# A change to a kernel

A Trainium2 kernel in raw Bass. Each change is traced through the code before it is run; then its result is given, and at the end why.

## The inputs

From the reference program:

~~~python
kernel_name = 'mk_decoder_preln_d1_seqx_r2_9893c3'
~~~

The reference program's inputs, by name, type and shape:

~~~text
x: float32 [8, 512, 512]
ctx_1024: float32 [8, 512, 512]
L0_attn_queries: float32 [4, 128, 512]
L0_attn_combiners: float32 [4, 512, 128]
L0_xattn_Wq: float32 [512, 512]
L0_xattn_bq: float32 [512]
L0_xattn_Wk: float32 [512, 512]
L0_xattn_bk: float32 [512]
L0_xattn_Wv: float32 [512, 512]
L0_xattn_bv: float32 [512]
L0_ffn_router_w: float32 [512, 16]
L0_ffn_router_b: float32 [16]
L0_ffn_w_gate: float32 [16, 512, 704]
L0_ffn_w_up: float32 [16, 512, 704]
L0_ffn_w_down: float32 [16, 704, 512]
L0_ffn_sw_gate: float32 [512, 704]
L0_ffn_sw_up: float32 [512, 704]
L0_ffn_sw_down: float32 [704, 512]
~~~

## The kernel

This version passes the check below. Parts that the changes do not touch are left out, as marked.

~~~python
from contextlib import ExitStack
import concourse.bass as bass
from concourse import mybir
F32 = mybir.dt.float32
F32R = mybir.dt.float32r
BF16 = mybir.dt.bfloat16
I32 = mybir.dt.int32
U32 = mybir.dt.uint32
ALU = mybir.AluOpType
ACT = mybir.ActivationFunctionType
AX_X = mybir.AxisListType.X
P = 128
B, S, D = 8, 512, 512
NT = S // P
NC = D // P
H = NC
N = B * S
E, K, F = 16, 2, 704
CAP = -(-5 * N * K // (4 * E))
ET = CAP // P
NSLOT = E * ET
FC = -(-F // P)
FH = F - (FC - 1) * P
GU = 2 * (FC - 1) + 1
WC = GU + FC
PAD = CAP
EPS = 1e-5
SCALE = float(D) ** -0.5
BANKS = 8
ROWS = 98
XS = 3
def three_pass(pe, out, parts, between=()):
    last = None
    todo = []
    for lh, ll, rh, rl in parts:
        todo += [(lh, rh), (lh, rl), (ll, rh)]
    for i, (left, right) in enumerate(todo):
        last = pe.matmul(out, left, right, start=(i == 0), stop=(i == len(todo) - 1))
        if i % 3 == 2 and between:
            between.pop(0)()
    return last
def build(nc, a):
    Y = nc.dram_tensor("tokens_normed", (N + PAD, D), F32, kind="Internal").ap()
    with ExitStack() as ctx:
        def sb(name, shape, dt):
            return ctx.enter_context(nc.sbuf_tensor(name, shape, dt))
        base, _ = nc.bump_sbuf(ROWS * D * 4)
        placed = []
        def at(row, shape, dt=F32):
            placed.append(row)
            return nc.alloc_sbuf_tensor_at(f"buffer{len(placed)}", [P] + shape, dt, offset=base + int(row * D * 4))
        shared = {
# ... lines 53 to 55 left out
            "ps": [ctx.enter_context(nc.psum_tensor(f"ps{i}", [P, 512], F32)) for i in range(BANKS)],
# ... lines 57 to 59 left out
def phase1(nc, ctx, a, Y, shared, at):
# ... lines 61 to 63 left out
    def sb(name, shape, dt):
        return ctx.enter_context(nc.sbuf_tensor(name, shape, dt))
    def sem(name):
        return ctx.enter_context(nc.semaphore(name))
    BANK = {"Y1T": (0, 1, 2, 3), "V": (4, 5, 6, 7), "Y2T": (0, 1, 2, 3), "L": (0,), "Q": (4, 5, 6, 7),
# ... lines 69 to 71 left out
    LAST_BANK = {"Y2T": (5, 6, 7, 4), "L": (4,), "X": (5,), "Z": (4,)}
    def bank_of(step, b, i=0):
        return ps[(LAST_BANK if b == B - 1 and step in LAST_BANK else BANK)[step][i]]
    s_mm = {k: ctx.enter_context(nc.semaphore(f"s_mm_{k}")) for k in BANK}
    s_ev = {k: ctx.enter_context(nc.semaphore(f"s_ev_{k}")) for k in BANK}
    def filled(eng, step, b, i=0):
        eng.wait_ge(s_mm[step], len(BANK[step]) * b + i + 1)
    def drained(eng, step, b, i=0):
        if 0 <= b < B:
            eng.wait_ge(s_ev[step], len(BANK[step]) * b + i + 1)
    WH, WL = at(22, [NC, D], F32R), at(26, [NC, D], F32R)
    VWH, VWL = at(30, [NC, D], F32R), at(34, [NC, D], F32R)
    QT = at(0, [H, H, P])
    CT = at(4, [H, H * P])
# ... lines 86 to 90 left out
    before = sb("before", [P, P], BF16)
# ... lines 92 to 100 left out
    G = at(12, [H * P])
    M = at(13, [H * P])
# ... lines 103 to 141 left out
    s_bkb, s_init, s_wh, s_whi = sem("s_bkb"), sem("s_init"), sem("s_wh"), sem("s_whi")
# ... lines 143 to 152 left out
    s_zero, s_pad = sem("s_zero"), sem("s_pad")
    s_dve = sem("s_dve")
    s_count, s_cnt = sem("s_count"), sem("s_cnt")
    def sync(sp):
        def load_x(b):
            if b >= XS:
                sp.wait_ge(s_out, 16 * (b - XS + 1))
            sp.dma_start(x[b % XS][:], a["x"][b].rearrange("(t p) d -> p t d", p=P)).then_inc(s_x[b % XS], 16)
        load_x(0)
        for dst, src in ((bias_col[:, 0:NC], a["bq"].rearrange("(c p) -> p c", p=P)),
                         (bias_col[:, NC:2 * NC], a["bk"].rearrange("(c p) -> p c", p=P)),
                         (bv_all[:], a["bv"].partition_broadcast(P)),
                         (rb_all[:], a["rb"].partition_broadcast(P)),
                         (rw[:], a["rw"].rearrange("(c p) e -> p c e", p=P))):
            with nc.allow_non_contiguous_dma(reason="a few columns of biases"):
                sp.dma_start(dst, src).then_inc(s_small, 16)
        sp.dma_start(prob[:], a["WqT"].rearrange("(c p) n -> p c n", p=P)).then_inc(s_wraw[0], 16)
        sp.dma_start(wk_raw[:], a["WkT"].rearrange("(c p) n -> p c n", p=P)).then_inc(s_wraw[1], 16)
        sp.dma_start(y2[:], a["Wv"].rearrange("(c p) n -> p c n", p=P)).then_inc(s_wraw[2], 16)
        sp.dma_start(CT[:], a["CT"]).then_inc(s_w, 16)
        sp.dma_start(QT[:], a["QT"]).then_inc(s_w, 16)
        load_x(1)
        load_x(2)
        def step(name, b):
            if name == "C":
                if b >= 1:
                    sp.wait_ge(s_cl, NC * b)
                sp.dma_start(craw[:], a["ctxT"][b].rearrange("(c p) k -> p c k", p=P)).then_inc(s_c, 16)
            if name == "PV":
                rows = slice(b * S, (b + 1) * S)
                sp.wait_ge(s_y2, NT * (b + 1))
                sp.wait_ge(s_yout, 16 * b)
                sp.dma_start(Y[rows, :].rearrange("(t p) d -> p t d", p=P), y2[:]).then_inc(s_yout, 16)
                sp.wait_ge(s_base, NT * (b + 1))
                sp.wait_ge(s_out, 16 * b)
                sp.dma_start(out[rows, :].rearrange("(t p) d -> p t d", p=P), x[b % XS][:]).then_inc(s_out, 16)
                if b + XS < B:
                    load_x(b + XS)
        return step
    def gpsimd(pool):
        n_pool = [0]
        def link(ins):
            n_pool[0] += 1
            ins.then_inc(s_pool, 1)
            pool.wait_ge(s_pool, n_pool[0])
        link(pool.memset(ident[:], 0.0))
        pool.affine_select(out=ident[:], in_=ident[:], compare_op=ALU.not_equal, fill=1.0, base=0,
                           pattern=[[-1, P]], channel_multiplier=1).then_inc(s_const, 1)
        link(pool.memset(before[:], 1.0))
        pool.affine_select(out=before[:], in_=before[:], compare_op=ALU.is_gt, fill=0.0, base=0,
                           pattern=[[1, P]], channel_multiplier=-1).then_inc(s_const, 1)
        pool.memset(ones[:], 1.0).then_inc(s_const, 1)
        pool.memset(count[:], 0.0).then_inc(s_const, 1)
        pool.memset(slot_list[:], 0.0).then_inc(s_const, 1)
        pool.memset(magic[:], 0x5F3759E0).then_inc(s_const, 1)
        pool.iota(iota_lo[:], [[1, P]], 0, 0, True).then_inc(s_const, 1)
        pool.iota(iota_e[:], [[1, E]], 0, 0, True).then_inc(s_const, 1)
        pool.iota(token_no[:], [[P, B * NT]], 0, 1, True).then_inc(s_const, 1)
        pool.iota(pad_no[:], [[0, E], [P, ET]], N, 1, True).then_inc(s_const, 1)
        pool.memset(vh[:, 0, :].bitcast(F32), 0.0).then_inc(s_zero, 1)
        pool.wait_ge(s_zero, 1)
        for dst in (Y, out):
            pool.dma_start(dst[N:N + PAD, :].rearrange("(t p) d -> p t d", p=P),
                           vh[:, 0, :].bitcast(F32).unsqueeze(1).to_broadcast([P, PAD // P, D])).then_inc(s_pad, 16)
        pool.wait_ge(s_pad, 32)
        def step(name, b):
            if name == "C":
                if b >= 1:
                    filled(pool, "SC", b - 1, NT - 1)
                for c in range(NC):
                    pool.wait_ge(s_ch, NC * b + c + 1)
                    pool.tensor_tensor(cl[:, c, :], craw[:, c, :], ch[:, c, :].bitcast(F32),
                                       ALU.subtract).then_inc(s_cl, 1)
            if name == "PV":
                for t in range(NT):
                    pool.wait_ge(s_y2, NT * b + t + 1)
                    pool.tensor_tensor(x[b % XS][:, t, :], x[b % XS][:, t, :], y2[:, t, :],
                                       ALU.add).then_inc(s_base, 1)
            if name == "LN1":
                for t in range(NT):
                    pool.wait_ge(s_y1, NT * b + t + 1)
                    pool.tensor_tensor(x[b % XS][:, t, :], x[b % XS][:, t, :], bv_all[:], ALU.add)\
                        .then_inc(s_xb, 1)
        return step
    def scalar(act):
        def copy(dst, src):
            return act.activation(dst, src, ACT.Copy)
        def normalise(k, dst, b, done):
            act.wait_ge(s_stat[k], b + 1)
            for t in range(NT):
                act.activation(dst[:, t, :], x[b % XS][:, t, :], ACT.Identity, bias=shift[k][:, t:t + 1],
                               scale=rstd[k][:, t:t + 1]).then_inc(done, 1)
        def normalise_x2(b):
            if b >= 1:
                act.wait_ge(s_yout, 16 * b)
                act.wait_ge(s_base, NT * b)
                filled(act, "Y2T", b - 1, NC - 1)
            normalise(2, y2, b, s_y2)
        def step(name, b):
# ... lines 252 to 256 left out
            if name == "T":
                for q in range(H):
                    filled(act, "T", b, q)
                    bank = bank_of("T", b, q)
                    copy(y[:, q, :], bank[:]).then_inc(s_ev["T"], 1)
            if name == "M":
                filled(act, "M", b)
                bank = bank_of("M", b, 0)
                copy(M[:], bank[:]).then_inc(s_ev["M"], 1)
            if name == "LN1":
                filled(act, "M", b)
# ... lines 268 to 270 left out
            if name == "INIT":
                act.wait_ge(s_wraw[2], 16)
                for c in range(NC):
                    copy(VWH[:, c, :], y2[:, c, :]).then_inc(s_wh, 1)
                for c in range(NC):
                    filled(act, "W", 0, c)
                    bank = bank_of("W", b, c)
                    copy(WH[:, c, :], bank[:]).then_inc(s_whi, 1)
            if name == "Y1T":
                for c in range(NC):
                    filled(act, "Y1T", b, c)
                    bank = bank_of("Y1T", b, c)
                    copy(y1h[:, c, :], bank[:]).then_inc(s_y1h, 1)
            if name == "Y2T":
                for c in range(NC):
                    filled(act, "Y2T", b, c)
                    bank = bank_of("Y2T", b, c)
                    copy(prob[:, c, :], bank[:]).then_inc(s_ev["Y2T"], 1)
            if name == "L":
                act.wait_ge(s_lg, b + 1)
# ... lines 291 to 299 left out
            if name == "G":
                filled(act, "G", b)
                bank = bank_of("G", b, 0)
                copy(G[:], bank[:]).then_inc(s_ev["G"], 1)
                for c in range(NC):
                    filled(act, "YT", b, c)
                    bank = bank_of("YT", b, c)
                    copy(yT[:, c, :], bank[:]).then_inc(s_ev["YT"], 1)
            if name == "SC":
                for t in range(NT):
# ... lines 310 to 314 left out
            if name == "PT":
                for c in range(NT):
                    filled(act, "PT", b, c)
                    bank = bank_of("PT", b, c)
                    copy(ph[:, c, :], bank[:]).then_inc(s_ph, 1)
            if name == "C":
                act.wait_ge(s_c, 16 * (b + 1))
                if b >= 1:
                    filled(act, "SC", b - 1, NT - 1)
                for c in range(NC):
                    copy(ch[:, c, :], craw[:, c, :]).then_inc(s_ch, 1)
            if name == "V":
                for t in range(NT):
                    filled(act, "V", b, t)
                    bank = bank_of("V", b, t)
                    copy(vh[:, t, :], bank[:]).then_inc(s_vh, 1)
                    if t == 1 and b >= 1:
                        normalise_x2(b - 1)
        return step
    def vector(dve):
        n_dve = [0]
        def link(ins):
            n_dve[0] += 1
            ins.then_inc(s_dve, 1)
            dve.wait_ge(s_dve, n_dve[0])
        def inverse_deviation(k):
            link(dve.tensor_scalar(veps[:], mv[:, :, 1], EPS, None, ALU.add))
            link(dve.tensor_scalar(rstd[k][:].bitcast(I32), veps[:].bitcast(I32), 1, -1,
                                   ALU.logical_shift_right, ALU.bitwise_xor))
            link(dve.tensor_tensor(rstd[k][:].bitcast(I32), rstd[k][:].bitcast(I32), magic[:], ALU.add))
            for _ in range(3):
                link(dve.tensor_tensor(rt[:], rstd[k][:], rstd[k][:], ALU.mult))
                link(dve.scalar_tensor_tensor(rt[:], rt[:], -0.5, veps[:], ALU.mult, ALU.mult))
                link(dve.scalar_tensor_tensor(rstd[k][:], rt[:], 1.5, rstd[k][:], ALU.add, ALU.mult))
        def deviations(k, b, used):
            src = x[b % XS]
            for t in range(NT):
                last = dve.bn_stats(stats[:, t, :], src[:, t, :])
            link(last)
            for t in range(NT):
                last = dve.bn_aggr(mv[:, t, :], stats[:, t, :])
            link(last)
            dve.wait_ge(used, NT * b)
            inverse_deviation(k)
            dve.scalar_tensor_tensor(shift[k][:], mv[:, :, 0], -1.0, rstd[k][:], ALU.mult, ALU.mult)\
                .then_inc(s_stat[k], 1)
# ... lines 361 to 365 left out
        def step(name, b):
            if name == "INIT":
                for c in range(NC):
                    dve.wait_ge(s_wh, c + 1)
                    last = dve.tensor_tensor(VWL[:, c, :], y2[:, c, :], VWH[:, c, :].bitcast(F32), ALU.subtract)
                last.then_inc(s_wh, 1)
                for c in range(NC):
                    dve.wait_ge(s_whi, c + 1)
                    filled(dve, "W", 0, c)
                    bank = bank_of("W", b, c)
                    dve.tensor_tensor(WL[:, c, :], bank[:], WH[:, c, :].bitcast(F32), ALU.subtract).then_inc(s_ev["W"], 1)
                filled(dve, "KR", 0)
                bank = bank_of("KR", b, 0)
# ... lines 379 to 394 left out
            if name == "V":
                for t in range(NT):
                    dve.wait_ge(s_vh, NT * b + t + 1)
                    bank = bank_of("V", b, t)
                    dve.tensor_tensor(vl[:, t, :], bank[:], vh[:, t, :].bitcast(F32), ALU.subtract)\
                        .then_inc(s_ev["V"], 1)
            if name == "KROW":
# ... lines 402 to 410 left out
            if name == "Y1T":
                for c in range(NC):
                    dve.wait_ge(s_y1h, NC * b + c + 1)
                    filled(dve, "Y1T", b, c)
                    bank = bank_of("Y1T", b, c)
                    dve.tensor_tensor(y1l[:, c, :], bank[:], y1h[:, c, :].bitcast(F32), ALU.subtract).then_inc(s_ev["Y1T"], 1)
            if name == "Q":
                for c in range(NC):
# ... lines 419 to 421 left out
                    dve.scalar_tensor_tensor(ql[:, c, :], bank[:], qbias[:, 2 * c:2 * c + 1],
                                                   qh[:, c, :].bitcast(F32), ALU.add, ALU.subtract).then_inc(s_ev["Q"], 1)
            if name == "SC":
                dve.wait_ge(s_krow, b + 1)
                for t in range(NT):
# ... lines 427 to 430 left out
                    dve.tensor_scalar(nbias[:, t:t + 1], mr[:, t:t + 1], krow[:, t:t + 1], -SCALE,
                                      ALU.subtract, ALU.mult).then_inc(s_nb, 1)
            if name == "PT":
                for c in range(NT):
                    dve.wait_ge(s_ph, NT * b + c + 1)
                    filled(dve, "PT", b, c)
                    bank = bank_of("PT", b, c)
                    dve.tensor_tensor(pl[:, c, :], bank[:], ph[:, c, :].bitcast(F32), ALU.subtract).then_inc(s_ev["PT"], 1)
            if name == "PV":
                drained(dve, "SC", b, NT - 1)
# ... lines 441 to 508 left out
            if name == "ONEHOT":
# ... lines 510 to 512 left out
                for n in range(K * NT):
                    k, t = divmod(n, NT)
                    hi = slot_hi[:, k, t:t + 1]
                    dve.tensor_scalar(oh_lo[n][:], iota_lo[:], slot_lo[:, k, t:t + 1], None,
                                      ALU.is_equal).then_inc(s_oh, 1)
                    dve.tensor_scalar(oh_hi[n][:, 0:NSLOT], iota_lo[:, 0:NSLOT], hi,
                                      idw[:, k, t:t + 1], ALU.is_equal, ALU.mult).then_inc(s_oh, 1)
                    dve.tensor_scalar(oh_hi[n][:, NSLOT:2 * NSLOT], iota_lo[:, 0:NSLOT], hi,
                                      gate[:, k, t:t + 1], ALU.is_equal, ALU.mult).then_inc(s_oh, 1)
            if name == "Z":
# ... lines 523 to 526 left out
                if b == B - 1:
                    dve.tensor_tensor(slot_index[:], slot_list[:, 0:NSLOT], pad_no[:], ALU.add)\
                        .then_inc(s_index, 1)
        return step
    def tensor(pe):
        def f32_group(out, pairs):
            for i, (left, right) in enumerate(pairs):
                last = pe.matmul(out, left, right, start=(i == 0), stop=(i == len(pairs) - 1))
            return last
        def transposes(step, b, src, c):
            for t in range(NT):
                last = pe.transpose(bank_of(step, b, c)[:, t * P:(t + 1) * P], src[:, t, c * P:(c + 1) * P],
                                    ident[:])
            last.then_inc(s_mm[step], 1)
        def logit_products(b):
            def product(t, c):
                ins = pe.matmul(bank_of("L", b)[:, t * E:(t + 1) * E], prob[:, c, t * P:(t + 1) * P], rw[:, c, :],
                                start=(c == 0), stop=(c == NC - 1))
                if (t, c) == (NT - 1, NC - 1):
                    ins.then_inc(s_mm["L"], 1)
            return [lambda t=t, c=c: product(t, c) for t in range(NT) for c in range(NC)]
        pe.wait_ge(s_const, 10)
        def step(name, b):
# ... lines 550 to 569 left out
            if name == "V":
                if b == 0:
                    pe.wait_ge(s_wh, NC + 1)
                pe.wait_ge(s_cl, NC * (b + 1))
                drained(pe, "PV", b - 1, 3)
                drained(pe, "A", b, 2)
                for t in range(NT):
                    if t == 1:
                        drained(pe, "Z", b - 2)
                    cols = slice(t * P, (t + 1) * P)
                    three_pass(pe, bank_of("V", b, t)[:], [(ch[:, c, cols], cl[:, c, cols], VWH[:, c, :], VWL[:, c, :])
                                                           for c in range(NC)]).then_inc(s_mm["V"], 1)
            if name == "Y1T":
# ... lines 583 to 587 left out
            if name == "Y2T":
                pe.wait_ge(s_y2, NT * (b + 1))
                for c in range(NC):
                    drained(pe, "Y1T", b + 1, c)
                    if b == B - 1 and c == 0:
                        drained(pe, "Z", b - 1)
                    transposes("Y2T", b, y2, c)
            if name == "Q":
                drained(pe, "Y1T", b, NC - 1)
                if b == 0:
                    drained(pe, "W", 0, NC - 1)
                    drained(pe, "QB", 0)
                logits = logit_products(b - 1) if b >= 1 else []
                for c in range(NC):
                    drained(pe, "V", b, c)
                    if c == 1 and b >= 1:
                        drained(pe, "Y2T", b - 1, NC - 1)
                    cols = slice(c * P, (c + 1) * P)
                    three_pass(pe, bank_of("Q", b, c)[:], [(WH[:, j, cols], WL[:, j, cols], y1h[:, j, :], y1l[:, j, :])
                                                           for j in range(NC)],
                               logits if c > 0 else []).then_inc(s_mm["Q"], 1)
                while logits:
                    logits.pop(0)()
            if name == "L" and b == B - 1:
                drained(pe, "Y2T", b, NC - 1)
                for product in logit_products(b):
                    product()
            if name == "G":
# ... lines 616 to 621 left out
                for q in range(H):
                    cols = slice(q * P, (q + 1) * P)
                    last = f32_group(bank_of("G", b)[:, cols], [(y[:, t, cols], y[:, t, cols]) for t in range(NT)])
                last.then_inc(s_mm["G"], 1)
                drained(pe, "Q", b - 1, 1)
# ... lines 627 to 637 left out
            if name == "SC":
                drained(pe, "Q", b, NC - 1)
                drained(pe, "YT", b + 1, 3)
                for t in range(NT):
                    cols = slice(t * P, (t + 1) * P)
                    three_pass(pe, bank_of("SC", b, t)[:], [(qh[:, c, cols], ql[:, c, cols], ch[:, c, :], cl[:, c, :])
                                                            for c in range(NC)]).then_inc(s_mm["SC"], 1)
            if name == "X":
# ... lines 646 to 652 left out
            if name == "M":
                drained(pe, "T", b, H - 1)
                for h in range(H):
                    cols = slice(h * P, (h + 1) * P)
                    last = f32_group(bank_of("M", b)[:, cols], [(QT[:, h, q, :], y[:, q, cols]) for q in range(H)])
                last.then_inc(s_mm["M"], 1)
            if name == "PT":
# ... lines 660 to 663 left out
            if name == "A":
# ... lines 665 to 668 left out
                for t in range(NT):
                    if t == NT - 1:
                        drained(pe, "PT", b - 1, 0)
                    for h in range(H):
                        cols = slice(h * P, (h + 1) * P)
                        last = pe.matmul(bank_of("A", b, t)[:, cols], yT[:, h, t * P:(t + 1) * P], M[:, cols],
                                         start=True, stop=True)
                    last.then_inc(s_mm["A"], 1)
            if name == "PV":
                drained(pe, "PT", b, NT - 1)
                for t in range(NT):
                    cols = slice(t * P, (t + 1) * P)
                    three_pass(pe, bank_of("PV", b, t)[:], [(ph[:, c, cols], pl[:, c, cols], vh[:, c, :], vl[:, c, :])
                                                            for c in range(NT)]).then_inc(s_mm["PV"], 1)
            if name == "Z":
# ... lines 684 to 688 left out
                last.then_inc(s_mm["Z"], 1)
        return step
    return {"sync": sync, "gpsimd": gpsimd, "scalar": scalar, "vector": vector, "tensor": tensor,
            "filled": filled, "drained": drained, "s_cl": s_cl, "s_krow": s_krow, "s_xb": s_xb, "s_base": s_base,
            "s_yout": s_yout, "s_out": s_out, "s_index": s_index}
def phase2(nc, ctx, a, Y, shared, at, attn):
    out = a["out"]
    ident, slot_list, slot_index = shared["ident"], shared["slot_list"], shared["slot_index"]
    filled, drained = attn["filled"], attn["drained"]
    RING = 22
    RAW = 6
    TMP = 3
    def sem(name):
        return ctx.enter_context(nc.semaphore(name))
    ps = shared["ps"]
    gate_bank = [ps[0], ps[2]]
    up_bank = [ps[1], ps[3]]
    down_bank = [ps[4], ps[5]]
    x_bank = [ps[6], ps[7]]
    wraw = [at(i, [D]) for i in range(RAW)]
    wh = [at(6 + 2 * i, [D], F32R) for i in range(RING)]
    wl = [at(7 + 2 * i, [D], F32R) for i in range(RING)]
    xn = [at(52, [ET, D]), at(84, [ET, D])]
    xh, xl = at(57, [NC, CAP], F32R), at(62, [NC, CAP], F32R)
    hh, hl = at(68, [FC, CAP], F32R), at(75.5, [FC, CAP], F32R)
    silu = [at(row, [512]) for row in (50, 67, 83)]
    ht = [at(row, [512]) for row in (96, 97, 51)]
    ost = at(89, [ET, D])
    s_zero, s_raw = sem("t_zero"), [sem(f"t_raw{i}") for i in range(RAW)]
    s_wh, s_wl = sem("t_wh"), sem("t_wl")
    s_xn = [sem("t_xn0"), sem("t_xn1")]
    s_xg = [sem("t_xg0"), sem("t_xg1")]
    s_xT, s_xh, s_xl = sem("t_xT"), sem("t_xh"), sem("t_xl")
    s_gu, s_silu, s_ht, s_hh, s_hl = sem("t_gu"), sem("t_silu"), sem("t_ht"), sem("t_hh"), sem("t_hl")
    s_down, s_ost = sem("t_down"), sem("t_ost")
    s_add = [sem(f"t_add{i}") for i in range(ET)]
    groups = [(0, g, NT, g == B - 1) for g in range(B)] + [(1 + e, e, ET, True) for e in range(E)]
    NG = len(groups)
    tiles_of = [tiles for _, _, tiles, _ in groups]
    tiles_before = [sum(tiles_of[:g]) for g in range(NG + 1)]
    def cuts(g):
        n = tiles_of[g] * P
        return [(0, n)] if n <= 512 else [(0, n // 2), (n // 2, n // 2)]
    units = [(g, c, j) for g in range(NG) for c in range(FC) for j in range(len(cuts(g)))]
    unit_no = {u: n for n, u in enumerate(units)}
    n_chunks = (1 + E) * WC
    FIRST = 14
    ahead = {"V": [("WEIGHTS", (0, 2))], "Q": [("WEIGHTS", (2, 6)), ("WEIGHTS", (6, 8))], "SC": [("LOAD", 0)],
             "PT": [("TOKENS", 0), ("WEIGHTS", (8, FIRST))]}
    order = []
    for i in range(-1, B):
# ... lines 740 to 747 left out
        for name, b in steps:
            if 0 <= b < (1 if name == "INIT" else B):
                order.append((name, b))
            if i == B - 1:
                order += ahead.get(name, [])
    router = {(0, 2): [("Y2T", B - 1)], (0, 3): [("L", B - 1)], (0, 5): [("X", B - 1)],
              (1, 1): [("ONEHOT", B - 1)], (1, 2): [("Z", B - 1)]}
    def ring_slot_free(eng, n):
        if n < 4:
            filled(eng, "A", B - 1, NT - 1)
        elif n < 6:
            eng.wait_ge(attn["s_cl"], NC * B)
        elif n < 8:
            eng.wait_ge(attn["s_out"], 16 * (B - 2))
        elif n < 16:
            filled(eng, "Q", B - 1, NC - 1)
        elif n < 18:
            filled(eng, "Y1T", B - 1, NC - 1)
            eng.wait_ge(attn["s_krow"], B)
        elif n < 20:
            filled(eng, "Z", B - 1)
        else:
            eng.wait_ge(attn["s_out"], 16 * (B - 1))
    def split_after(g, step):
        job, _, _, last = groups[g]
        if g == 0 and step in (0, 1, 2):
            return [FIRST + step]
        if g == 1 and step == 3:
            return list(range(FIRST + 3, RING))
        if not last:
            return []
        done = range(GU, WC) if step == "down" else range(2 * step, min(2 * step + 2, GU))
        return [job * WC + i + RING for i in done if job * WC + i + RING < n_chunks]
    def wait_last_use(eng, n):
        job, i = divmod(n, WC)
        g = B - 1 + job
        if i < GU:
            eng.wait_ge(s_gu, unit_no[(g, i // 2, len(cuts(g)) - 1)] + 1)
        else:
            eng.wait_ge(s_down, tiles_before[g + 1])
    def adds_of(g, t):
        return sum(tiles > t for tiles in tiles_of[:g])
    def rows_of(c):
        return P if c < FC - 1 else FH
    def tail(g):
        after = tiles_of[g + 1] if g + 1 < NG else 0
        for t in range(max(tiles_of[g], after)):
            if t < after:
                yield "x", g + 1, t
            if t < tiles_of[g]:
                yield "down", g, t
    def sync(sp):
        step = attn["sync"](sp)
        def load_tokens(g):
            if g >= 2:
                sp.wait_ge(s_xT, tiles_before[g - 1])
            sp.dma_start(xn[g % 2][:, 0:NT, :], Y[g * S:(g + 1) * S, :].rearrange("(t p) d -> p t d", p=P))\
              .then_inc(s_xn[g % 2], 16)
        def load_weights(n):
            if n >= RAW:
                sp.wait_ge(s_wl, n - RAW + 1)
            elif n == 0:
                filled(sp, "M", B - 1)
            job, i = divmod(n, WC)
            sp.dma_start(wraw[n % RAW][:], a["wts"][job, :, i * D:(i + 1) * D]).then_inc(s_raw[n % RAW], 16)
        for name, b in order:
            if name == "WEIGHTS":
                for n in range(*b):
                    load_weights(n)
            elif name == "LOAD":
                filled(sp, "SC", B - 1, NT - 1)
                sp.wait_ge(attn["s_yout"], 16)
                load_tokens(0)
            elif name != "TOKENS":
                step(name, b)
        for n in range(FIRST, RING):
            load_weights(n)
        sp.wait_ge(attn["s_yout"], 16 * B)
        sp.wait_ge(attn["s_base"], NT * B)
        filled(sp, "L", B - 1)
        for g in range(1, B):
            load_tokens(g)
        for n in range(RING, n_chunks):
            load_weights(n)
        sp.wait_ge(attn["s_out"], 16 * B)
    def gpsimd(pool):
        step = attn["gpsimd"](pool)
        def split(n):
            pool.wait_ge(s_wh, n + 1)
            pool.tensor_tensor(wl[n % RING][:], wraw[n % RAW][:], wh[n % RING][:].bitcast(F32),
                               ALU.subtract).then_inc(s_wl, 1)
        def slots(e, t):
            return bass.IndirectOffsetOnAxis(ap=slot_index[:, e * ET + t:e * ET + t + 1], axis=0)
        def gather(g):
            pool.wait_ge(s_xT, tiles_before[g - 1])
            for t in range(ET):
                pool.indirect_dma_start(xn[g % 2][:, t, :], None, Y[:, :], slots(groups[g][1], t),
                                        bounds_check=N + PAD - 1).then_inc(s_xg[g % 2], 16)
        for name, b in order:
            if name == "WEIGHTS":
                for n in range(*b):
                    split(n)
            elif name not in ("LOAD", "TOKENS"):
                step(name, b)
        for g, (job, part, tiles, last) in enumerate(groups):
            if g + 1 < NG and groups[g + 1][0] > 0:
                if g + 1 == B:
                    pool.wait_ge(attn["s_yout"], 16 * B)
                    pool.wait_ge(attn["s_index"], 1)
                gather(g + 1)
            for c in range(FC):
                for n in split_after(g, c):
                    split(n)
            for t in range(tiles):
                pool.wait_ge(s_ost, tiles_before[g] + t + 1)
                if job == 0:
                    pool.wait_ge(attn["s_out"], 16 * (part + 1))
                    pool.dma_start(out[part * S + t * P:part * S + (t + 1) * P, :], ost[:, t, :],
                                   accum_op=ALU.add).then_inc(s_add[t], 16)
                    continue
                if t == 0:
                    for i in range(ET):
                        pool.wait_ge(s_add[i], 16 * adds_of(g, i))
                pool.indirect_dma_start(out[:, :], slots(part, t), ost[:, t, :], None,
                                        bounds_check=N + PAD - 1, compute_op=ALU.add).then_inc(s_add[t], 16)
            for n in split_after(g, "down"):
                split(n)
        for i in range(ET):
            pool.wait_ge(s_add[i], 16 * adds_of(NG, i))
    def scalar(act):
        step = attn["scalar"](act)
        def copy(dst, src):
            return act.activation(dst, src, ACT.Copy)
        def split(n):
            act.wait_ge(s_raw[n % RAW], 16 * (n // RAW + 1))
            if n >= RING:
                wait_last_use(act, n - RING)
            else:
                ring_slot_free(act, n)
            copy(wh[n % RING][:], wraw[n % RAW][:]).then_inc(s_wh, 1)
        def x_hi(g, t):
            n = tiles_before[g] + t
            act.wait_ge(s_xT, n + 1)
            copy(xh[:, :, t * P:(t + 1) * P], x_bank[n % 2][:].rearrange("p (c n) -> p c n", c=NC))\
                .then_inc(s_xh, 1)
        def h_hi(u):
            g, c, j = units[u]
            first, n = cuts(g)[j]
            act.wait_ge(s_ht, u + 1)
            copy(hh[0:rows_of(c), c, first:first + n], ht[u % TMP][0:rows_of(c), 0:n]).then_inc(s_hh, 1)
        for name, b in order:
            if name == "WEIGHTS":
                for n in range(*b):
                    split(n)
            elif name == "TOKENS":
                for t in range(NT):
                    x_hi(0, t)
            elif name != "LOAD":
                step(name, b)
        act.wait_ge(attn["s_xb"], NT * B)
        for g in range(NG):
            for c in range(FC):
                for j, (first, n) in enumerate(cuts(g)):
                    u = unit_no[(g, c, j)]
                    if u >= TMP:
                        act.wait_ge(s_ht, u - TMP + 1)
                    act.wait_ge(s_gu, u + 1)
                    bank = gate_bank[u % 2] if c < FC - 1 else up_bank[u % 2]
                    act.activation(silu[u % TMP][0:rows_of(c), 0:n], bank[0:rows_of(c), 0:n], ACT.Silu)\
                       .then_inc(s_silu, 1)
                    if u > unit_no[(g, 0, 0)]:
# ... lines 919 to 924 left out
            h_hi(u)
            for m in split_after(g, FC - 1):
                split(m)
            for what, gx, t in tail(g):
                if what == "x":
                    x_hi(gx, t)
            for m in split_after(g, "down"):
                split(m)
    def vector(dve):
        step = attn["vector"](dve)
        def x_lo(g, t):
            n = tiles_before[g] + t
            dve.wait_ge(s_xh, n + 1)
            cols = slice(t * P, (t + 1) * P)
            dve.tensor_tensor(xl[:, :, cols], x_bank[n % 2][:].rearrange("p (c n) -> p c n", c=NC),
                              xh[:, :, cols].bitcast(F32), ALU.subtract).then_inc(s_xl, 1)
        def h_lo(u):
            g, c, j = units[u]
            first, n = cuts(g)[j]
            rows = rows_of(c)
            dve.wait_ge(s_hh, u + 1)
            dve.tensor_tensor(hl[0:rows, c, first:first + n], ht[u % TMP][0:rows, 0:n],
                              hh[0:rows, c, first:first + n].bitcast(F32), ALU.subtract).then_inc(s_hl, 1)
        for name, b in order:
            if name == "TOKENS":
                for t in range(NT):
                    x_lo(0, t)
            elif name not in ("LOAD", "WEIGHTS"):
                step(name, b)
        dve.memset(hh[FH:P, FC - 1, :].bitcast(F32), 0.0).then_inc(s_zero, 1)
        dve.memset(hl[FH:P, FC - 1, :].bitcast(F32), 0.0).then_inc(s_zero, 1)
        for g, (job, part, _, _) in enumerate(groups):
            for c in range(FC):
                for j, (first, n) in enumerate(cuts(g)):
                    u = unit_no[(g, c, j)]
                    if u >= TMP:
                        dve.wait_ge(s_hl, u - TMP + 1)
                    dve.wait_ge(s_silu, u + 1)
                    rows = slice(0, P) if c < FC - 1 else slice(FH, 2 * FH)
                    dve.tensor_tensor(ht[u % TMP][0:rows_of(c), 0:n], up_bank[u % 2][rows, 0:n],
                                      silu[u % TMP][0:rows_of(c), 0:n], ALU.mult).then_inc(s_ht, 1)
                    if u > unit_no[(g, 0, 0)]:
                        h_lo(u - 1)
                    for name, b in router.get((g, c), []):
                        step(name, b)
            h_lo(u)
            for what, gx, t in tail(g):
                if what == "x":
                    x_lo(gx, t)
                    continue
                n = tiles_before[g] + t
                dve.wait_ge(s_down, n + 1)
                if n == 0:
                    dve.wait_ge(attn["s_out"], 16 * B)
                if adds_of(g, t):
                    dve.wait_ge(s_add[t], 16 * adds_of(g, t))
                if job == 0:
                    dve.tensor_copy(ost[:, t, :], down_bank[n % 2][:]).then_inc(s_ost, 1)
                else:
                    gate = NSLOT + part * ET + t
                    dve.tensor_scalar(ost[:, t, :], down_bank[n % 2][:], slot_list[:, gate:gate + 1], None,
                                      ALU.mult).then_inc(s_ost, 1)
    def tensor(pe):
        step = attn["tensor"](pe)
        def transpose_tile(g, t):
            n = tiles_before[g] + t
            if t == 0 and groups[g][0] == 0:
                pe.wait_ge(s_xn[g % 2], 16 * (g // 2 + 1))
            if groups[g][0] > 0:
# ... lines 994 to 998 left out
            for c in range(NC):
                ins = pe.transpose(x_bank[n % 2][:, c * P:(c + 1) * P], xn[g % 2][:, t, c * P:(c + 1) * P],
                                   ident[:])
            ins.then_inc(s_xT, 1)
        for name, b in order:
            if name == "TOKENS":
                for t in range(NT):
                    transpose_tile(0, t)
            elif name not in ("LOAD", "WEIGHTS"):
                step(name, b)
        for g, (job, _, tiles, _) in enumerate(groups):
            base = job * WC
            pe.wait_ge(s_xl, tiles_before[g + 1])
            for c in range(FC):
                for j, (first, n) in enumerate(cuts(g)):
                    u = unit_no[(g, c, j)]
                    if u >= 2:
                        pe.wait_ge(s_ht, u - 1)
                    else:
                        drained(pe, "PV", B - 1, 2 * u)
                    cols = slice(first, first + n)
                    chunks = ([(gate_bank, 2 * c)] if c < FC - 1 else []) + [(up_bank, min(2 * c + 1, GU - 1))]
                    for bank, i in chunks:
                        m = base + i
                        pe.wait_ge(s_wl, m + 1)
                        ins = three_pass(pe, bank[u % 2][:, 0:n], [
                            (wh[m % RING][:, d * P:(d + 1) * P], wl[m % RING][:, d * P:(d + 1) * P],
                             xh[:, d, cols], xl[:, d, cols]) for d in range(NC)])
                    ins.then_inc(s_gu, 1)
                    if (g, c) == (1, 2):
                        pe.wait_ge(s_ost, 3)
                    for name, b in router.get((g, c), []):
                        step(name, b)
            for what, gx, t in tail(g):
                if what == "x":
                    transpose_tile(gx, t)
                    continue
                n = tiles_before[g] + t
                if n >= 2:
                    pe.wait_ge(s_ost, n - 1)
                if n == 0:
                    pe.wait_ge(s_zero, 2)
                if n == 1:
                    drained(pe, "X", B - 1)
                if n == NT:
                    drained(pe, "Z", B - 1)
                cols = slice(t * P, (t + 1) * P)
                for c in range(FC):
                    m = base + GU + c
                    if t == 0:
                        pe.wait_ge(s_wl, m + 1)
                        pe.wait_ge(s_hl, unit_no[(g, c, len(cuts(g)) - 1)] + 1)
                    for i, (left, right) in enumerate(((hh, wh), (hh, wl), (hl, wh))):
                        ins = pe.matmul(down_bank[n % 2][:], left[:, c, cols], right[m % RING][:],
                                        start=(c == 0 and i == 0), stop=(c == FC - 1 and i == 2))
                ins.then_inc(s_down, 1)
    block = ctx.enter_context(nc.Block())
    block.sync(sync)
    block.gpsimd(gpsimd)
    block.scalar(scalar)
    block.vector(vector)
    block.tensor(tensor)
def kernel(x, ctx_1024, L0_attn_queries, L0_attn_combiners, L0_xattn_Wq, L0_xattn_bq, L0_xattn_Wk, L0_xattn_bk,
           L0_xattn_Wv, L0_xattn_bv, L0_ffn_router_w, L0_ffn_router_b, L0_ffn_w_gate, L0_ffn_w_up, L0_ffn_w_down,
           L0_ffn_sw_gate, L0_ffn_sw_up, L0_ffn_sw_down):
    import numpy as np
    import concourse.bacc as bacc
    from concourse.bass_utils import run_bass_kernel_spmd
    def chunks(gate, up, down):
        j = gate.shape[0]
        full = (FC - 1) * P
        g = gate.reshape(j, NC, P, F)
        u = up.reshape(j, NC, P, F)
        pairs = np.stack([g[..., :full].reshape(j, NC, P, FC - 1, P), u[..., :full].reshape(j, NC, P, FC - 1, P)], 4)
        pairs = pairs.transpose(0, 2, 3, 4, 1, 5).reshape(j, P, (GU - 1) * D)
        mixed = np.concatenate([g[..., full:], u[..., full:]], 3).transpose(0, 2, 1, 3).reshape(j, P, D)
        d = np.pad(down, ((0, 0), (0, FC * P - F), (0, 0))).reshape(j, FC, P, D).transpose(0, 2, 1, 3)
        return np.concatenate([pairs, mixed, d.reshape(j, P, FC * D)], 2)
    q = np.asarray(L0_attn_queries).reshape(H, P, H, P)
    c = np.asarray(L0_attn_combiners).reshape(H, H, P, P)
    gate, up, down, sgate, sup, sdown = (np.asarray(w) for w in (
        L0_ffn_w_gate, L0_ffn_w_up, L0_ffn_w_down, L0_ffn_sw_gate, L0_ffn_sw_up, L0_ffn_sw_down))
    arrays = {
        "x": np.asarray(x),
        "ctxT": np.ascontiguousarray(np.asarray(ctx_1024).transpose(0, 2, 1)),
        "QT": np.ascontiguousarray(q.transpose(3, 0, 2, 1)),
        "CT": np.ascontiguousarray(c.transpose(2, 1, 0, 3)).reshape(P, H, H * P),
        "WqT": np.ascontiguousarray(np.asarray(L0_xattn_Wq).T),
        "WkT": np.ascontiguousarray(np.asarray(L0_xattn_Wk).T),
        "Wv": np.asarray(L0_xattn_Wv),
        "bq": np.asarray(L0_xattn_bq), "bk": np.asarray(L0_xattn_bk), "bv": np.asarray(L0_xattn_bv),
        "rw": np.asarray(L0_ffn_router_w), "rb": np.asarray(L0_ffn_router_b),
        "wts": np.concatenate([chunks(sgate[None], sup[None], sdown[None]), chunks(gate, up, down)], 0),
    }
    nc = bacc.Bacc("TRN2", target_bir_lowering=False, num_devices=1)
    args = {k: nc.dram_tensor(f"in_{k}", v.shape, F32, kind="ExternalInput").ap() for k, v in arrays.items()}
    args["out"] = nc.dram_tensor("out_tokens", (N + PAD, D), F32, kind="ExternalOutput").ap()
    build(nc, args)
    r = run_bass_kernel_spmd(nc, [{f"in_{k}": v for k, v in arrays.items()}], core_ids=[0])
    return r.results[0]["out_tokens"][:N].reshape(B, S, D)
~~~

## The check

Each version is built for the chip and then run in the instruction-level simulator with its race detector on. The run must end, and the outputs must be finite and agree with the reference within bounds. A version can fail by a data race, a semaphore race, a deadlock, NaN or inf, wrong values, a read of memory that it has not written, or a refusal by the build. The simulator fills memory that was never written with NaN and refuses most reads of bytes that still belong to an earlier tile. The race detector takes semaphore waits and drains, with what follows from them, as order. Queue order serves between TensorE's matmuls and transposes, except in the row-tile case below; on another engine it does not order a compute instruction's write after an earlier compute instruction's read, whatever the distance. It also counts as data races, when nothing orders them, two engines on one PSUM bank and 32-partition quadrant, reads included; two matmuls from different row tiles of one tiling mode into one bank and quadrant; and two Pool instructions in which different Q7 cores both read or both write the same 16 partitions, the cores being counted from each operand's start partition. A wait on an engine's compute instruction covers its earlier compute instructions. Most reads of SBUF or PSUM bytes last written under another tensor's name are refused, padding included.

## Change 1, to the kernel above

~~~diff
--- before.py
+++ after.py
@@ -714,8 +714,8 @@
     silu = [at(row, [512]) for row in (50, 67, 83)]
     ht = [at(row, [512]) for row in (96, 97, 51)]
     ost = at(89, [ET, D])
-    s_zero, s_raw = sem("t_zero"), [sem(f"t_raw{i}") for i in range(RAW)]
-    s_wh, s_wl = sem("t_wh"), sem("t_wl")
+    s_raw = [sem(f"t_raw{i}") for i in range(RAW)]
+    s_wh, s_wl, s_wlast = sem("t_wh"), sem("t_wl"), sem("t_wlast")
     s_xn = [sem("t_xn0"), sem("t_xn1")]
     s_xg = [sem("t_xg0"), sem("t_xg1")]
     s_xT, s_xh, s_xl = sem("t_xT"), sem("t_xh"), sem("t_xl")
@@ -778,6 +778,11 @@
             return []
         done = range(GU, WC) if step == "down" else range(2 * step, min(2 * step + 2, GU))
         return [job * WC + i + RING for i in done if job * WC + i + RING < n_chunks]
+    def wait_lo(eng, n):
+        if n % WC == WC - 1:
+            eng.wait_ge(s_wlast, n // WC + 1)
+        else:
+            eng.wait_ge(s_wl, n - n // WC + 1)
     def wait_last_use(eng, n):
         job, i = divmod(n, WC)
         g = B - 1 + job
@@ -805,7 +810,7 @@
               .then_inc(s_xn[g % 2], 16)
         def load_weights(n):
             if n >= RAW:
-                sp.wait_ge(s_wl, n - RAW + 1)
+                wait_lo(sp, n - RAW)
             elif n == 0:
                 filled(sp, "M", B - 1)
             job, i = divmod(n, WC)
@@ -833,6 +838,8 @@
     def gpsimd(pool):
         step = attn["gpsimd"](pool)
         def split(n):
+            if n % WC == WC - 1:
+                return
             pool.wait_ge(s_wh, n + 1)
             pool.tensor_tensor(wl[n % RING][:], wraw[n % RAW][:], wh[n % RING][:].bitcast(F32),
                                ALU.subtract).then_inc(s_wl, 1)
@@ -884,7 +891,11 @@
                 wait_last_use(act, n - RING)
             else:
                 ring_slot_free(act, n)
-            copy(wh[n % RING][:], wraw[n % RAW][:]).then_inc(s_wh, 1)
+            if n % WC == WC - 1:
+                copy(wl[n % RING][FH:P], wraw[n % RAW][FH:P])
+                copy(wh[n % RING][0:FH], wraw[n % RAW][0:FH]).then_inc(s_wh, 1)
+            else:
+                copy(wh[n % RING][:], wraw[n % RAW][:]).then_inc(s_wh, 1)
         def x_hi(g, t):
             n = tiles_before[g] + t
             act.wait_ge(s_xT, n + 1)
@@ -894,6 +905,8 @@
             g, c, j = units[u]
             first, n = cuts(g)[j]
             act.wait_ge(s_ht, u + 1)
+            if c == FC - 1:
+                copy(hh[FH:P, c, first:first + n], ht[u % TMP][0:FH, 0:n])
             copy(hh[0:rows_of(c), c, first:first + n], ht[u % TMP][0:rows_of(c), 0:n]).then_inc(s_hh, 1)
         for name, b in order:
             if name == "WEIGHTS":
@@ -951,8 +964,6 @@
                     x_lo(0, t)
             elif name not in ("LOAD", "WEIGHTS"):
                 step(name, b)
-        dve.memset(hh[FH:P, FC - 1, :].bitcast(F32), 0.0).then_inc(s_zero, 1)
-        dve.memset(hl[FH:P, FC - 1, :].bitcast(F32), 0.0).then_inc(s_zero, 1)
         for g, (job, part, _, _) in enumerate(groups):
             for c in range(FC):
                 for j, (first, n) in enumerate(cuts(g)):
@@ -967,6 +978,11 @@
                         h_lo(u - 1)
                     for name, b in router.get((g, c), []):
                         step(name, b)
+                if (g, c) == (0, FC - 2) or (g >= B and c == 1):
+                    m = job * WC + WC - 1
+                    dve.wait_ge(s_wh, m + 1)
+                    dve.tensor_tensor(wh[m % RING][FH:P], wraw[m % RAW][FH:P], wl[m % RING][FH:P].bitcast(F32),
+                                      ALU.subtract).then_inc(s_wlast, 1)
             h_lo(u)
             for what, gx, t in tail(g):
                 if what == "x":
@@ -1020,7 +1036,7 @@
                     chunks = ([(gate_bank, 2 * c)] if c < FC - 1 else []) + [(up_bank, min(2 * c + 1, GU - 1))]
                     for bank, i in chunks:
                         m = base + i
-                        pe.wait_ge(s_wl, m + 1)
+                        wait_lo(pe, m)
                         ins = three_pass(pe, bank[u % 2][:, 0:n], [
                             (wh[m % RING][:, d * P:(d + 1) * P], wl[m % RING][:, d * P:(d + 1) * P],
                              xh[:, d, cols], xl[:, d, cols]) for d in range(NC)])
@@ -1036,8 +1052,6 @@
                 n = tiles_before[g] + t
                 if n >= 2:
                     pe.wait_ge(s_ost, n - 1)
-                if n == 0:
-                    pe.wait_ge(s_zero, 2)
                 if n == 1:
                     drained(pe, "X", B - 1)
                 if n == NT:
@@ -1046,11 +1060,13 @@
                 for c in range(FC):
                     m = base + GU + c
                     if t == 0:
-                        pe.wait_ge(s_wl, m + 1)
+                        wait_lo(pe, m)
                         pe.wait_ge(s_hl, unit_no[(g, c, len(cuts(g)) - 1)] + 1)
-                    for i, (left, right) in enumerate(((hh, wh), (hh, wl), (hl, wh))):
-                        ins = pe.matmul(down_bank[n % 2][:], left[:, c, cols], right[m % RING][:],
-                                        start=(c == 0 and i == 0), stop=(c == FC - 1 and i == 2))
+                    passes = [(hh, wh), (hh, wl), (hl, wh)] if c < FC - 1 else [(hh, wh), (hl, wh)]
+                    for i, (left, right) in enumerate(passes):
+                        rows = slice(0, FH) if c == FC - 1 and i == 1 else slice(0, P)
+                        ins = pe.matmul(down_bank[n % 2][:], left[rows, c, cols], right[m % RING][rows],
+                                        start=(c == 0 and i == 0), stop=(c == FC - 1 and i == 1))
                 ins.then_inc(s_down, 1)
     block = ctx.enter_context(nc.Block())
     block.sync(sync)
@@ -1072,7 +1088,7 @@
         pairs = np.stack([g[..., :full].reshape(j, NC, P, FC - 1, P), u[..., :full].reshape(j, NC, P, FC - 1, P)], 4)
         pairs = pairs.transpose(0, 2, 3, 4, 1, 5).reshape(j, P, (GU - 1) * D)
         mixed = np.concatenate([g[..., full:], u[..., full:]], 3).transpose(0, 2, 1, 3).reshape(j, P, D)
-        d = np.pad(down, ((0, 0), (0, FC * P - F), (0, 0))).reshape(j, FC, P, D).transpose(0, 2, 1, 3)
+        d = np.concatenate([down, down[:, F - FH:]], 1).reshape(j, FC, P, D).transpose(0, 2, 1, 3)
         return np.concatenate([pairs, mixed, d.reshape(j, P, FC * D)], 2)
     q = np.asarray(L0_attn_queries).reshape(H, P, H, P)
     c = np.asarray(L0_attn_combiners).reshape(H, H, P, P)
~~~

### Trace

1. The diff, hunk by hunk.
 - Semaphores: `t_zero` goes, `s_wlast` comes.
 - `wait_lo` waits on `s_wlast` for chunks with n % 17 == 16, else on `s_wl` with a reduced count.
 - `load_weights` waits through `wait_lo(sp, n - RAW)`.
 - Pool `split` skips each job's last chunk.
 - ACT `split` writes `wl[FH:P]` and `wh[0:FH]` for that chunk.
 - `h_hi` also writes `hh[FH:P]` for c = 5.
 - DVE loses both memsets and gains a subtraction into `wh[FH:P]` at (0, 4) and at c == 1 for g >= 8.
 - PE uses `wait_lo`, loses the wait on `s_zero`, and runs two passes for c = 5, the second on 64 rows.
 - Host: the last down chunk repeats its 64 rows instead of zero padding.

2. Constants. F = 704, FC = 6, FH = 64, GU = 11, WC = 17. CAP = 640, ET = 5, B = 8, RING = 22, RAW = 6. The last chunks are 16, 33, 50, ..., 288.

3. Host layout. `np.concatenate([down, down[:, F - FH:]], 1)` has 704 + 64 = 768 = 6·128 rows, so the reshape holds. Chunk c = 5 has rows 640..703 in partitions 0..63 and again in 64..127.

4. Arithmetic for c = 5. `wh[0:64]` is the high part of W. `wl[64:128]` is the same rounding of the duplicate, and DVE stores raw minus it, the low part, in `wh[64:128]`. `hh[0:64]` and `hh[64:128]` both hold the high part of h. Pass 0 over 128 rows gives hi·hi + hi·lo. Pass 1 over rows 0..63 gives lo·hi. These are the former three products. `start` fires only at c = 0, i = 0, and `stop` at c = 5, i = 1, the last matmul. Values agree.

5. Is anything unwritten read? `hl[64:128]` at c = 5 is no longer written, but `rows = slice(0, FH)` for i == 1 keeps PE off it. `wl[0:64]` of the last chunk is unwritten for that chunk. PE's c = 5 passes name only `wh`, and DVE reads only `wl[FH:P]`, written by ACT under that name. Chunk 38, next in slot 16, rewrites all of `wl` and `wh`. For `hh[64:128]`, each unit (g, 5, j) writes its own columns: 512 in one cut, or 320 + 320, which covers every tile read.

6. Counts of `s_wl`. n = 0 waits 1; n = 15 waits 16; n = 17 waits 17, which is chunks 0..15 and 17; n = 287 waits 287 − 16 + 1 = 272, the total Pool makes. `s_wlast` for 16, 33 and 288 waits 1, 2 and 17. DVE increments once at g = 0 and 16 times for g = 8..23, 17 in all. Each semaphore has one incrementing engine. `s_wh` still rises once per chunk, so `pool.wait_ge(s_wh, n + 1)` stays exact.

7. Ordering of the new writes. DVE waits `s_wh >= m + 1`. That increment sits on ACT's second copy and covers its first. ACT had waited on the raw DMA and on `ring_slot_free` or `wait_last_use`. The overwrite of `wh[64:128]` therefore follows PE's last use of the slot. For m = 16 the waits are `Y1T`, B − 1 and `s_krow`, the same that guarded both rows before. Chunk 38 is written after `s_down`, and PE reached it only through `s_wlast`, so DVE's read and write precede it. `load_weights(22)` waits `s_wlast >= 1`, which covers both readers of raw slot 4.

8. `hh[64:128]` against PE. ACT waits `s_ht`, which follows `s_silu` and `s_gu` of the same unit, issued by PE after the previous group's down matmuls. The Trainium skill states that matmuls complete in program order. PE's read waits `s_hl` of the last unit at c = 5, where DVE had waited `s_hh`, and that increment covers both ACT copies. Reuse of `ht` waits `s_hl`, so both reads are covered.

9. The removed `s_zero` wait also told PE at n = 0 that DVE had finished its pre-loop work. The wait `pe.wait_ge(s_hl, ...)` for c = 0 in the same tile is on a later DVE instruction, so the order remains.

10. Legality. ACT reads partitions 0..63 and writes 64..127, one operand each, starting on a quadrant. DVE's two SBUF inputs both start at 64, so the hang condition on different quadrants does not arise. The 64-row matmul has both operands at partition 0. It occupies one row tile, with no matmul of another row tile in its mode writing that bank. The bank's reuse waits `s_ost`.

11. Can the DVE wait at (0, 4) hang? `split_after(0, 2)` is [16]. It needs load 16, which waits `wait_lo(10)`, an earlier Pool split. ACT's in-loop split lines are left out. After the loop ACT handles `split_after(g, FC - 1)`, which suggests step c is served no later than during c + 1, here c = 3. DVE waits after c = 4. No dependency on `s_wlast` arises before load 22.

12. Can the wait at g >= 8, c == 1 hang? Chunk 33 is split after the tail of g = 7, as 0·17 + 11 + 22 = 33; chunk 50 likewise after g = 8. `s_wh >= 34` is met before silu of (8, 0, 0). The reverse edge is tighter: chunk 39 is the first of `split_after(8, 0)`, and load 39 waits `wait_lo(33)`, that is `s_wlast >= 2`. DVE gives it only after its multiply for (8, 1, 1), which needs ACT's silu of (8, 1, 1). If ACT split 39 before that silu, the two would wait for ever. If it splits after the last cut of c = 1, all is met: silu is out, `h_hi` of the previous unit is out, and DVE reaches the subtraction.

13. The position of that ACT split lies in the lines left out after `if u > unit_no[(g, 0, 0)]:`. The printed lines show no cycle but do not exclude one. PE adds no edge: (8, 1, j) needs chunks 19 and 20, split in g = 1. Pool waiting for `s_wh >= 40` holds nothing DVE needs there.

14. Last group: g = 23 has m = 288, split after the down step of g = 22. No load waits on it, and PE's `wait_lo(288)` waits for 17, reached at c == 1.

15. Weighing. Values, first writes, counts and slot reuse all close. The riskiest new access is DVE's write of `wh[m % RING][FH:P]`, closed by `dve.wait_ge(s_wh, m + 1)` before it and PE's `wait_lo(pe, m)` after it. The one open risk is a deadlock around chunk 39 if the unseen ACT split precedes the second silu of c = 1. On the printed lines the forecast is a pass, with deadlock the main alternative.

Verdict before the run: it passes the check (chance of passing: 64 in 100).

### Result

The version passed the check.

## Why change 1 passed

A near version failed with a data race:

~~~text
RaceCondition: Serialization hazard (Pool instruction with Q7 core 4 reading SBUF partitions 64-79 then Pool instruction with Q7 core 0 reading SBUF partitions 64-79): the earlier instruction is Pool instruction #132 and engine Pool is only synchronized with Pool instructions through #130 when the current instruction issues; two Q7 cores both reading, or both writing, the same 16 SBUF partitions at the same time can corrupt data and hang the Pool engine (seen on trn2 hardware). Make the Pool engine wait for the earlier instruction's completion before it issues the current one.
Earlier instruction:
[cut]
~~~

From that version to this one (the hunks that bear on the fault; 4 others are left out):

~~~diff
--- before.py
+++ after.py
@@ -779,4 +779,9 @@
         done = range(GU, WC) if step == "down" else range(2 * step, min(2 * step + 2, GU))
         return [job * WC + i + RING for i in done if job * WC + i + RING < n_chunks]
+    def wait_lo(eng, n):
+        if n % WC == WC - 1:
+            eng.wait_ge(s_wlast, n // WC + 1)
+        else:
+            eng.wait_ge(s_wl, n - n // WC + 1)
     def wait_last_use(eng, n):
         job, i = divmod(n, WC)
@@ -834,9 +839,9 @@
         step = attn["gpsimd"](pool)
         def split(n):
+            if n % WC == WC - 1:
+                return
             pool.wait_ge(s_wh, n + 1)
-            hi, lo, rows = wh[n % RING], wl[n % RING], slice(0, P)
-            if n % WC == WC - 1:
-                hi, lo, rows = lo, hi, slice(FH, P)
-            pool.tensor_tensor(lo[rows], wraw[n % RAW][rows], hi[rows].bitcast(F32), ALU.subtract).then_inc(s_wl, 1)
+            pool.tensor_tensor(wl[n % RING][:], wraw[n % RAW][:], wh[n % RING][:].bitcast(F32),
+                               ALU.subtract).then_inc(s_wl, 1)
         def slots(e, t):
             return bass.IndirectOffsetOnAxis(ap=slot_index[:, e * ET + t:e * ET + t + 1], axis=0)
@@ -974,4 +979,9 @@
                     for name, b in router.get((g, c), []):
                         step(name, b)
+                if (g, c) == (0, FC - 2) or (g >= B and c == 1):
+                    m = job * WC + WC - 1
+                    dve.wait_ge(s_wh, m + 1)
+                    dve.tensor_tensor(wh[m % RING][FH:P], wraw[m % RAW][FH:P], wl[m % RING][FH:P].bitcast(F32),
+                                      ALU.subtract).then_inc(s_wlast, 1)
             h_lo(u)
             for what, gx, t in tail(g):
~~~

The weakest place is who computes the low half of each job's last down chunk, the one with `n % WC == WC - 1`. Its operands start at partition 64.

The near version gave it to Pool: `rows = slice(FH, P)` with `pool.tensor_tensor(lo[rows], ...)`. Its neighbours on Pool start at partition 0. Counted from an operand's start, core 0 reads partitions 64-79 there, while core 4 reads them in a start-0 instruction. The message names exactly that pair of accesses. `pool.wait_ge(s_wh, n + 1)` waits on ACT, not on the earlier Pool instruction, so Pool was synchronized only through #130, not #132. The pair is likely a full-width split followed by the half-width one; the message's details are cut.

The rule comes from the message and the check. The Trainium skill's GPSIMD page adds that consecutive Pool instructions are no barrier between cores.

Here Pool returns early at that chunk, and DVE does `dve.wait_ge(s_wh, m + 1)` and the subtraction, then increments `s_wlast`. `wait_lo` carries this to SP and PE, with `n - n // WC + 1` correcting the count for Pool's skipped chunks. Both DVE inputs start at 64, so they share a quadrant.

On a chip. No chip run of this version is shown, and a pass in the simulator leaves that open.

The trace in hindsight. Steps 6 and 7 decided it: counts and the ACT, DVE, PE chain around `s_wlast`. No step asked why Pool skips this chunk, so the Q7 core rule behind the near failure was missed.

Step 11 is false in "No dependency on `s_wlast` arises before load 22": PE runs `wait_lo(pe, 16)` in the tail of g = 0, while load 22 follows `load_tokens(7)`, which waits `s_xT` >= 24, reached in the tail of g = 4. DVE serves that wait after (0, 4), so nothing breaks.

Steps 11 to 13 rested partly on left-out ACT lines. The pass settles the doubt about chunk 39: no deadlock occurs in the simulator.

To carry over. When a Pool compute instruction is narrowed to operands starting at another partition, check that Pool waits for its own earlier instructions touching the same 16 partitions; if the work moves to another engine instead, recount every wait on the old semaphore.
